# A change to a kernel

A Trainium2 kernel in raw Bass for eight cores. Each change is traced through the code before it is run; then its result is given, and at the end why.

## The inputs

From the reference program:

~~~python
kernel_name = 'mk_dlrm_tower_d1_rec_r8_9e8cac'
~~~

The reference program's inputs, by name, type and shape, before any split over the cores:

~~~text
dense_ctx: float32 [2048, 16]
ids: int32 [2048, 40]
tbl_0: float32 [12500, 32]
tbl_1: float32 [125000, 32]
tbl_2: float32 [12500, 32]
tbl_3: float32 [1250, 32]
tbl_4: float32 [125000, 32]
tbl_5: float32 [1250, 32]
tbl_6: float32 [1000, 32]
tbl_7: float32 [1250, 32]
tbl_8: float32 [1000, 32]
tbl_9: float32 [1250, 32]
tbl_10: float32 [1000, 32]
tbl_11: float32 [1000, 32]
tbl_12: float32 [1000, 32]
tbl_13: float32 [125000, 32]
tbl_14: float32 [125000, 32]
tbl_15: float32 [1000, 32]
tbl_16: float32 [12500, 32]
tbl_17: float32 [12500, 32]
tbl_18: float32 [1250, 32]
tbl_19: float32 [1000, 32]
tbl_20: float32 [12500, 32]
tbl_21: float32 [1000, 32]
tbl_22: float32 [1000, 32]
tbl_23: float32 [1000, 32]
tbl_24: float32 [125000, 32]
tbl_25: float32 [1000, 32]
tbl_26: float32 [12500, 32]
tbl_27: float32 [12500, 32]
tbl_28: float32 [125000, 32]
tbl_29: float32 [12500, 32]
tbl_30: float32 [12500, 32]
tbl_31: float32 [1000, 32]
tbl_32: float32 [1250, 32]
tbl_33: float32 [1000, 32]
tbl_34: float32 [12500, 32]
tbl_35: float32 [12500, 32]
tbl_36: float32 [1000, 32]
tbl_37: float32 [1000, 32]
tbl_38: float32 [12500, 32]
tbl_39: float32 [1000, 32]
W_top1: float32 [32, 512]
b_top1: float32 [512]
W_top2: float32 [512, 256]
b_top2: float32 [256]
W_top3: float32 [256, 1]
L0_rec_W: float32 [780, 32, 32]
L0_rec_dense_w: float32 [780, 16]
L0_rec_dense_b: float32 [16]
L0_rec_gamma: float32 [16]
L0_rec_beta: float32 [16]
~~~

## The kernel

This version passes the check below.

~~~python
from contextlib import ExitStack
import concourse.bass as bass
from concourse import mybir
F32 = mybir.dt.float32
F32R = mybir.dt.float32r
I32 = mybir.dt.int32
U16 = mybir.dt.uint16
ALU = mybir.AluOpType
ACT = mybir.ActivationFunctionType
CORES = 8
P = 128
BATCH = 2048
NB = BATCH // CORES
BT = NB // P
FIELDS = 40
E = 32
D = 16
LN_EPS = 0.001
HID1, HID2 = 512, 256
M1, M2 = HID1 // P, HID2 // P
CF = P // E
CHUNKS = FIELDS // CF
BATCHES = [(J, Is) for J in range(CHUNKS) for Is in [(I, I + 1) if I < J else (I,) for I in range(0, J + 1, 2)]]
OPS = [(J, [(r, I) for r in rs for I in Is if CF * I + r < CF * J + CF - 1]) for J, Is in BATCHES for rs in ((0, 1), (2, 3))]
NO, N_BATCH = len(OPS), len(BATCHES)
FIRST_BATCH = [min(b for b in range(N_BATCH) if BATCHES[b][0] == J) for J in range(CHUNKS)]
UNIT0 = [sum(len(us) for _, us in OPS[:o]) for o in range(NO)]
NU = sum(len(us) for _, us in OPS)
W_BLOCK0 = [J * (J + 1) // 2 for J in range(CHUNKS + 1)]
T_RING, PROD_RING, RED_LAG = 3, 6, 2
def tile_of(o, n):
    return (n + len(OPS[o - 1][1]) * (o % 2)) % CF
TILE_UNITS = [[UNIT0[o] + n for o in range(NO) for n in range(len(OPS[o][1])) if tile_of(o, n) == tile]
              for tile in range(CF)]
HOT_FIELDS = [6, 8, 10, 11, 12, 15, 19, 21, 22, 23, 25, 31, 33, 36, 37, 39, 3, 5, 7, 9]
GATHER_FIELDS = [f for f in range(FIELDS) if f not in HOT_FIELDS]
HOT_CHUNKS = (0, 1, 3, 4, 6)
GATHER_CHUNKS = (2, 5, 7, 8, 9)
HOT_K = {0: 8, 1: 8, 3: 8, 4: 8, 6: 10}
ONES = [(J, k) for J in HOT_CHUNKS for k in range(HOT_K[J])]
ONES_RING = 14
DVE_BEFORE = {
    (0, 0): 0, (0, 1): 0, (0, 2): 0, (0, 3): 0, (0, 4): 0, (0, 5): 0,
    (1, 0): 0, (1, 1): 0, (1, 2): 0, (1, 4): 2, (1, 5): 2, (1, 6): 2,
    (3, 0): 4, (3, 2): 4, (3, 4): 4, (3, 6): 6,
    (4, 0): 7, (4, 2): 8, (4, 3): 9, (4, 5): 10, (4, 6): 10,
    (6, 0): 16, (6, 2): 18, (6, 4): 19, (6, 6): 20, (6, 8): 21,
}
ACT_ONES = [q for q, block in enumerate(ONES) if block not in DVE_BEFORE]
ROW_BLOCKS = max(HOT_K.values())
_FIELDS_OF = {J: (HOT_FIELDS[CF * HOT_CHUNKS.index(J):] if J in HOT_CHUNKS else GATHER_FIELDS[CF * GATHER_CHUNKS.index(J):])[:CF]
              for J in range(CHUNKS)}
ORDER = [f for J in range(CHUNKS) for f in _FIELDS_OF[J]]
TBL0 = {J: sum(CF * HOT_K[i] for i in HOT_CHUNKS if i < J) for J in HOT_CHUNKS}
TBL_BLOCKS = sum(CF * HOT_K[i] for i in HOT_CHUNKS)
W_CHUNKS = [0, 3, 5, 7, 8, CHUNKS]
W_PARTS = [(W_BLOCK0[a], W_BLOCK0[b]) for a, b in zip(W_CHUNKS, W_CHUNKS[1:])]
DW_CHUNKS = [0, 4, 6, 8, CHUNKS]
DW_PARTS = [(UNIT0[2 * FIRST_BATCH[a]], UNIT0[2 * FIRST_BATCH[b]] if b < CHUNKS else NU)
            for a, b in zip(DW_CHUNKS, DW_CHUNKS[1:])]
LOADS = [
    ('idx', 0), ('ids', 0), ('table', 0), ('ids', 1), ('w', 0), ('table', 1), ('dw', 0), ('ids', 3), ('table', 3),
    ('ident', 0), ('w', 1), ('gathered', 2), ('ids', 4), ('table', 4), ('dw', 1), ('ids', 6), ('w', 2), ('table', 6),
    ('gathered', 5), ('dw', 2), ('w', 3), ('gathered', 7), ('w', 4), ('dw', 3), ('const', 0),
]
_COPY_AFTER = [2, 4, 6, 8, 11, 13, 16, 16, 16, 16]
ACT_STEPS = [step for n in range(len(ACT_ONES) + 1)
             for step in [('copy', J) for J in range(CHUNKS) if _COPY_AFTER[J] == n] + [('ones', q) for q in ACT_ONES[n:n + 1]]]
PIECES = {b: [] for b in range(-1, N_BATCH)}
PIECES[-1] = [('pick', ONES.index((0, k))) for k in range(HOT_K[0])]
for _J in range(1, CHUNKS):
    _first, _count = FIRST_BATCH[_J - 1], FIRST_BATCH[_J] - FIRST_BATCH[_J - 1]
    if _J in GATHER_CHUNKS:
        PIECES[FIRST_BATCH[_J] - 1].append(('rows', _J))
    else:
        for _k in range(HOT_K[_J]):
            PIECES[_first + _k * _count // HOT_K[_J]].append(('pick', ONES.index((_J, _k))))
PACE = 640
WARM_START, WARM_STATS, WARM_NORM = 22, 4, 3
def dlrm_tower(nc, dram, y_out):
    with ExitStack() as stack:
        def sb(name, shape, dt=F32):
            return stack.enter_context(nc.sbuf_tensor(name, shape, dt))
        def psum(name, shape):
            return stack.enter_context(nc.psum_tensor(name, shape, F32))
        def sem(name):
            return stack.enter_context(nc.semaphore(name))
        t_ps = psum("t_ps", [P, T_RING, 2, 2, NB])
        h_ps = psum("h_ps", [P, 512])
        plain_ps = psum("plain_ps", [P, 2, NB])
        w = sb("w", [P, W_BLOCK0[CHUNKS], P])
        dw = sb("dw", [P, NU * D])
        n_idx = len(GATHER_FIELDS) * BT
        idx = sb("idx", [P, n_idx + 2 * ROW_BLOCKS], I32)
        row_no = idx[:, n_idx:].bitcast(F32).rearrange("p (s k) -> p s k", s=2)
        x_rows = sb("x_rows", [P, len(GATHER_CHUNKS), BT, P])
        hot_ids = sb("hot_ids", [P, len(HOT_CHUNKS), CF * NB], U16)
        pace = sb("pace", [P, PACE], U16)
        hot_tbl = sb("hot_tbl", [P, TBL_BLOCKS, E])
        hot_ones = sb("hot_ones", [P, ONES_RING, CF, NB])
        one = sb("one", [P, 1])
        x_cols = sb("x_cols", [P, CHUNKS, NB])
        prod = sb("prod", [P, PROD_RING, CF, NB])
        ident = sb("ident", [P, P])
        warm = sb("warm", [P, NB], F32R)
        h_sb = sb("h_sb", [P, NB])
        sel_sb = sb("sel_sb", [P, D])
        sel_t = sb("sel_t", [D, P])
        centre = sb("centre", [D, P])
        sel_c = sb("sel_c", [P, P])
        stats = sb("stats", [P, BT, 6])
        mv = sb("mv", [P, BT, 2])
        eps = sb("eps", [P, 1])
        std = sb("std", [P, BT])
        inv = sb("inv", [P, BT])
        no_use, no_use2 = sb("no_use", [P, 1]), sb("no_use2", [P, 1])
        gamma_sb = sb("gamma_sb", [P, 1])
        cat_t = sb("cat_t", [P, NB])
        y_sb = sb("y_sb", [1, NB])
        b1_sb = sb("b1_sb", [P, M1])
        spare = hot_ones[:].rearrange("p q c b -> p (q c b)")
        a1 = spare[:, 0:M1 * NB].rearrange("p (m b) -> p m b", m=M1)
        a2 = spare[:, M1 * NB:(M1 + M2) * NB].rearrange("p (m b) -> p m b", m=M2)
        scaled, normed = [spare[:, (M1 + M2 + n) * NB:(M1 + M2 + n + 1) * NB] for n in (0, 1)]
        w2_sb = spare[:, 2048:2048 + M1 * HID2].rearrange("p (m h) -> p m h", m=M1)
        w1_sb = spare[:, 3072:3072 + P]
        b2_sb = sb("b2_sb", [P, M2])
        w3_sb = sb("w3_sb", [P, M2])
        s_ids = sem("s_ids")
        s_ident_in = sem("s_ident_in")
        s_dw = [sem(f"s_dw{n}") for n in range(len(DW_PARTS))]
        s_const = sem("s_const")
        s_hot_ids = {J: sem(f"s_hot_ids{J}") for J in HOT_CHUNKS}
        s_hot_tbl = {J: sem(f"s_hot_tbl{J}") for J in HOT_CHUNKS}
        s_ones_dve = sem("s_ones_dve")
        s_ones_act = sem("s_ones_act")
        s_far = sem("s_far")
        s_one = sem("s_one")
        s_pace = sem("s_pace")
        s_picked = sem("s_picked")
        s_w = [sem(f"s_w{n}") for n in range(len(W_PARTS))]
        s_x = {J: sem(f"s_x{J}") for J in GATHER_CHUNKS}
        s_warm = sem("s_warm")
        s_plain = sem("s_plain")
        s_cols = sem("s_cols")
        s_t = sem("s_t")
        s_prod = sem("s_prod")
        s_red = sem("s_red")
        s_ones = sem("s_ones")
        s_h = sem("s_h")
        s_z = sem("s_z")
        s_eps = sem("s_eps")
        s_stats = sem("s_stats")
        s_var = sem("s_var")
        s_inv = sem("s_inv")
        s_centre = sem("s_centre")
        s_sel_c = sem("s_sel_c")
        s_centred = sem("s_centred")
        s_scaled = sem("s_scaled")
        s_inv_cols = sem("s_inv_cols")
        s_normed = sem("s_normed")
        s_std = sem("s_std")
        s_h1 = sem("s_h1")
        s_a1_act = sem("s_a1_act")
        s_a1_dve = sem("s_a1_dve")
        s_h2 = sem("s_h2")
        s_a2_act = sem("s_a2_act")
        s_a2_dve = sem("s_a2_dve")
        s_yps = sem("s_yps")
        s_y = sem("s_y")
        s_out = sem("s_out")
        CONSTS = [(sel_sb[:], "sel"), (sel_t[:], "sel_t"), (centre[:], "centre"), (gamma_sb[:], "gamma"),
                  (cat_t[:], "ctx_in"), (w1_sb, "w1"), (b1_sb[:], "b1"), (w2_sb, "w2"),
                  (b2_sb[:], "b2"), (w3_sb[:], "w3")]
        N_CONST = len(CONSTS)
        GATHERED = 16 * BT * CF
        def slots_of(o):
            n = len(OPS[o][1])
            if len(BATCHES[o // 2][1]) == 1:
                return t_ps[:, o % T_RING, 0:n, 0, :]
            return t_ps[:, o % T_RING].rearrange("p n s b -> p (n s) b")[:, 0:n, :]
        t_banks = t_ps[:].rearrange("p o n s b -> p (o n) (s b)")
        z_ps = plain_ps[:, 0, 0:BT * D].rearrange("p (t d) -> p t d", d=D)
        sel_c_ps = plain_ps[:, 1, 0:P]
        centred_ps = t_banks[:, 0, 0:NB]
        inv_ps = t_banks[:, 1, 0:NB]
        h1_ps = [t_banks[:, 2 + m, 0:NB] for m in range(M1)]
        h2_ps = [[t_banks[:, 0, 0:P], t_banks[:, 1, 0:P]], [h_ps[:, 0:P], plain_ps[:, 0, 0:P]]]
        y_ps = [t_banks[0:1, 2, 0:P], t_banks[0:1, 3, 0:P]]
        block = stack.enter_context(nc.Block())
        def load(step, n):
            if step == 'ids':
                h = HOT_CHUNKS.index(n)
                nc.sync.dma_start(hot_ids[:, h, :],
                                  dram["hot_ids"][h:h + 1, :].to_broadcast([P, CF * NB])).then_inc(s_hot_ids[n], 16)
            elif step == 'gathered':
                nc.sync.wait_ge(s_x[n], GATHERED)
            elif step == 'ident':
                nc.sync.dma_start(ident[:, :], dram["ident"]).then_inc(s_ident_in, 16)
            elif step == 'idx':
                nc.sync.dma_start(idx[:, :], dram["ids_in"]).then_inc(s_ids, 16)
            elif step == 'table':
                b0, b1 = TBL0[n], TBL0[n] + CF * HOT_K[n]
                nc.sync.dma_start(hot_tbl[:, b0:b1, :].rearrange("p b e -> p (b e)"),
                                  dram["hot_tables"][:, b0 * E:b1 * E]).then_inc(s_hot_tbl[n], 16)
            elif step == 'w':
                g0, g1 = W_PARTS[n]
                nc.sync.dma_start(w[:, g0:g1, :].rearrange("p g c -> p (g c)"), dram["w"][:, g0 * P:g1 * P]).then_inc(s_w[n], 16)
            else:
                cols = slice(DW_PARTS[n][0] * D, DW_PARTS[n][1] * D)
                nc.sync.dma_start(dw[:, cols], dram["dw"][:, cols]).then_inc(s_dw[n], 16)
        @block.sync
        def _(sp):
            for step, n in LOADS:
                if step != 'const':
                    load(step, n)
                    continue
                sp.wait_ge(s_picked, len(ONES))
                for dst, src in CONSTS:
                    sp.dma_start(dst, dram[src]).then_inc(s_const, 16)
            sp.wait_ge(s_y, BT)
            sp.dma_start(y_out, y_sb[:, :]).then_inc(s_out, 16)
            sp.wait_ge(s_out, 16)
        @block.gpsimd
        def _(pool):
            pool.wait_ge(s_ids, 16)
            for n, J in enumerate(GATHER_CHUNKS):
                for t in range(BT):
                    for c in range(CF):
                        at = (n * BT + t) * CF + c
                        if at:
                            if at > 1:
                                pool.wait_ge(s_pace, at - 1)
                            nc.gpsimd.memset(pace[:, :], 1).then_inc(s_pace, 1)
                        pool.indirect_dma_start(
                            x_rows[:, n, t, E * c:E * c + E], None, dram[f"tbl_{ORDER[CF * J + c]}"],
                            bass.IndirectOffsetOnAxis(ap=idx[:, at:at + 1], axis=0),
                        ).then_inc(s_x[J], 16)
        @block.scalar
        def _(act):
            def copy_y(t):
                act.wait_ge(s_yps, t + 1)
                nc.scalar.activation(y_sb[:, t * P:t * P + P], y_ps[t], ACT.Copy).then_inc(s_y, 1)
            act.wait_ge(s_one, 1)
            nc.scalar.activation(no_use[:, :], one[:, :], ACT.Abs)
            act.wait_ge(s_ids, 16)
            made = 0
            for step, n in ACT_STEPS:
                if step == 'copy':
                    if n in GATHER_CHUNKS:
                        act.wait_ge(s_plain, sum(J in GATHER_CHUNKS for J in range(n + 1)))
                    else:
                        act.wait_ge(s_picked, ONES.index((n, HOT_K[n] - 1)) + 1)
                    nc.scalar.activation(x_cols[:, n, :], plain_ps[:, 0, :], ACT.Copy).then_inc(s_cols, 1)
                    continue
                J, k = ONES[n]
                if made == 0 or ONES[ACT_ONES[made - 1]][0] != J:
                    act.wait_ge(s_hot_ids[J], 16)
                if n >= ONES_RING:
                    act.wait_ge(s_picked, n + 1 - ONES_RING)
                block = hot_ones[:, n % ONES_RING].rearrange("p c b -> p (c b)")
                nc.scalar.activation(block, hot_ids[:, HOT_CHUNKS.index(J), :], ACT.Abs,
                                     bias=row_no[:, 1, k:k + 1]).then_inc(s_far, 1)
                made += 1
                act.wait_ge(s_far, made)
                nc.scalar.activation(block, block, ACT.Relu, bias=one[:, 0:1], scale=-1.0).then_inc(s_ones_act, 1)
            act.wait_ge(s_const, 16 * N_CONST)
            act.wait_ge(s_eps, 1)
            nc.scalar.activation(no_use2[:, :], eps[:, :], ACT.Sqrt)
            act.wait_ge(s_centre, 1)
            nc.scalar.activation(sel_c[:, :], sel_c_ps, ACT.Copy).then_inc(s_sel_c, 1)
            act.wait_ge(s_red, NO)
            nc.scalar.activation(h_sb[:, :], h_ps[:, 0:NB], ACT.Copy).then_inc(s_h, 1)
            act.wait_ge(s_var, 1)
            nc.scalar.activation(std[:, :], mv[:, :, 1], ACT.Sqrt, bias=eps[:, :]).then_inc(s_std, 1)
            for m in range(0, M1, 2):
                act.wait_ge(s_h1, m + 1)
                nc.scalar.activation(a1[:, m, :], h1_ps[m], ACT.Relu, bias=b1_sb[:, m:m + 1]).then_inc(s_a1_act, 1)
            for t in range(BT):
                act.wait_ge(s_h2, M2 * t + 1)
                nc.scalar.activation(a2[:, 0, t * P:t * P + P], h2_ps[t][0], ACT.Relu,
                                     bias=b2_sb[:, 0:1]).then_inc(s_a2_act, 1)
                if t:
                    copy_y(t - 1)
            copy_y(BT - 1)
        @block.vector
        def _(dve):
            nc.vector.memset(one[:, :], 1.0).then_inc(s_one, 1)
            nc.vector.memset(warm[:, :].bitcast(F32), 1.0).then_inc(s_warm, 1)
            nc.vector.memset(h_ps[:, 0:NB], 1.0).then_inc(s_ones, 1)
            nc.vector.memset(eps[:, :], LN_EPS).then_inc(s_eps, 1)
            def ones(q):
                J, k = ONES[q]
                if k == 0:
                    dve.wait_ge(s_hot_ids[J], 16)
                if q >= ONES_RING:
                    dve.wait_ge(s_picked, q + 1 - ONES_RING)
                nc.vector.tensor_scalar(hot_ones[:, q % ONES_RING].rearrange("p c b -> p (c b)"),
                                        hot_ids[:, HOT_CHUNKS.index(J), :], row_no[:, 0, k:k + 1], None,
                                        ALU.is_equal).then_inc(s_ones_dve, 1)
            dve.wait_ge(s_ids, 16)
            for o, (J, units) in enumerate(OPS):
                n = len(units)
                for block, before in DVE_BEFORE.items():
                    if before == o:
                        ones(ONES.index(block))
                if o == 2 * FIRST_BATCH[J]:
                    dve.wait_ge(s_cols, J + 1)
                dve.wait_ge(s_t, o + 1)
                if o >= PROD_RING:
                    dve.wait_ge(s_red, o + 1 - PROD_RING)
                xj = x_cols[:, J, :].rearrange("p (u b) -> p u b", u=1).to_broadcast([P, n, NB])
                nc.vector.tensor_tensor(prod[:, o % PROD_RING, 0:n, :], slots_of(o), xj, ALU.mult).then_inc(s_prod, 1)
            dve.wait_ge(s_z, 1)
            for t in range(BT):
                last = nc.vector.bn_stats(stats[:, t, :], z_ps[:, t, :])
            last.then_inc(s_stats, 1)
            dve.wait_ge(s_stats, 1)
            for t in range(BT):
                last = nc.vector.bn_aggr(mv[:, t, :], stats[:, t, :])
            last.then_inc(s_var, 1)
            dve.wait_ge(s_const, 16 * N_CONST)
            dve.wait_ge(s_centred, 1)
            nc.vector.tensor_scalar(scaled, centred_ps, gamma_sb[:, 0:1], None, ALU.mult).then_inc(s_scaled, 1)
            dve.wait_ge(s_std, 1)
            nc.vector.reciprocal(inv[:, :], std[:, :]).then_inc(s_inv, 1)
            dve.wait_ge(s_scaled, 1)
            dve.wait_ge(s_inv_cols, 1)
            nc.vector.tensor_tensor(normed, inv_ps, scaled, ALU.mult).then_inc(s_normed, 1)
            for m in range(1, M1, 2):
                dve.wait_ge(s_h1, m + 1)
                nc.vector.tensor_scalar(a1[:, m, :], h1_ps[m], b1_sb[:, m:m + 1], 0.0, ALU.add, ALU.max).then_inc(s_a1_dve, 1)
            for t in range(BT):
                dve.wait_ge(s_h2, M2 * t + 2)
                nc.vector.tensor_scalar(a2[:, 1, t * P:t * P + P], h2_ps[t][1], b2_sb[:, 1:2], 0.0, ALU.add,
                                        ALU.max).then_inc(s_a2_dve, 1)
        @block.tensor
        def _(pe):
            def keep_up(n, spare):
                for _ in range(n):
                    nc.tensor.matmul(spare, warm[:, 0:P], warm[:, :], start=True, stop=True)
            def pick(q):
                J, k = ONES[q]
                if k == 0:
                    pe.wait_ge(s_hot_tbl[J], 16)
                    if J:
                        pe.wait_ge(s_cols, J)
                if (J, k) in DVE_BEFORE:
                    pe.wait_ge(s_ones_dve, sum(block in DVE_BEFORE for block in ONES[:q + 1]))
                else:
                    pe.wait_ge(s_ones_act, ACT_ONES.index(q) + 1)
                for c in range(CF):
                    last = nc.tensor.matmul(plain_ps[E * c:E * c + E, 0, :], hot_tbl[:, TBL0[J] + c * HOT_K[J] + k, :],
                                            hot_ones[:, q % ONES_RING, c, :], start=(k == 0), stop=(k == HOT_K[J] - 1),
                                            tile_position=(0, E * c))
                last.then_inc(s_picked, 1)
            def rows(J):
                if J == GATHER_CHUNKS[0]:
                    pe.wait_ge(s_ident_in, 16)
                pe.wait_ge(s_cols, J)
                pe.wait_ge(s_x[J], GATHERED)
                for t in range(BT):
                    last = nc.tensor.transpose(plain_ps[:, 0, t * P:t * P + P], x_rows[:, GATHER_CHUNKS.index(J), t, :],
                                               ident[:, :])
                last.then_inc(s_plain, 1)
            def interact(b):
                J, Is = BATCHES[b]
                pair = (2 * b, 2 * b + 1)
                for n, (first, _) in enumerate(W_PARTS):
                    if b == FIRST_BATCH[J] and W_BLOCK0[J] == first:
                        pe.wait_ge(s_w[n], 16)
                if J in Is:
                    pe.wait_ge(s_cols, J + 1)
                for slot, I in enumerate(Is):
                    for o in pair:
                        if slot == 0 and o >= T_RING:
                            pe.wait_ge(s_prod, o + 1 - T_RING)
                        mine = [r for r, of in OPS[o][1] if of == I]
                        for r in mine:
                            rows = slice(E * r, E * r + E)
                            last = nc.tensor.matmul(t_ps[:, o % T_RING, r % 2, slot, :], w[rows, W_BLOCK0[J] + I, :],
                                                    x_cols[rows, I, :], start=True, stop=True, tile_position=(E * r, 0))
                        if slot == len(Is) - 1:
                            last.then_inc(s_t, 1)
            def reduce(o):
                pe.wait_ge(s_prod, o + 1)
                if o == 0:
                    pe.wait_ge(s_ones, 1)
                for part, (first, _) in enumerate(DW_PARTS):
                    if UNIT0[o] == first:
                        pe.wait_ge(s_dw[part], 16)
                for n in range(len(OPS[o][1])):
                    u, tile = UNIT0[o] + n, tile_of(o, n)
                    last = nc.tensor.matmul(h_ps[E * tile:E * tile + D, 0:NB], dw[:, u * D:u * D + D],
                                            prod[:, o % PROD_RING, n, :], start=(u == TILE_UNITS[tile][0]),
                                            stop=(u == TILE_UNITS[tile][-1]), tile_position=(0, E * tile))
                last.then_inc(s_red, 1)
            def pieces(b):
                for piece, n in PIECES[b]:
                    if piece == 'pick':
                        pick(n)
                    else:
                        rows(n)
            pe.wait_ge(s_warm, 1)
            keep_up(WARM_START, plain_ps[:, 1, :])
            for b in range(N_BATCH):
                if b == 0:
                    pieces(-1)
                interact(b)
                if b >= RED_LAG:
                    reduce(2 * (b - RED_LAG))
                    reduce(2 * (b - RED_LAG) + 1)
                pieces(b)
            pe.wait_ge(s_const, 16 * N_CONST)
            pe.wait_ge(s_cols, CHUNKS)
            nc.tensor.matmul(sel_c_ps, sel_t[:, :], centre[:, :], start=True, stop=True).then_inc(s_centre, 1)
            for o in range(2 * (N_BATCH - RED_LAG), NO):
                reduce(o)
            def output(t):
                for m in range(M2):
                    pe.wait_ge(s_a2_dve if m else s_a2_act, t + 1)
                    last = nc.tensor.matmul(y_ps[t], w3_sb[:, m:m + 1], a2[:, m, t * P:t * P + P],
                                            start=(m == 0), stop=(m == M2 - 1))
                last.then_inc(s_yps, 1)
            def first_layer(m, values, start):
                rows = slice(2 * D * m, 2 * D * m + 2 * D)
                return nc.tensor.matmul(h1_ps[m], w1_sb[rows, :], values[rows, :], start=start, stop=not start,
                                        tile_position=(2 * D * m, 0))
            for m in range(M1):
                first_layer(m, cat_t, True)
            pe.wait_ge(s_sel_c, 1)
            pe.wait_ge(s_h, 1)
            for t in range(BT):
                last = nc.tensor.matmul(z_ps[:, t, :], h_sb[:, t * P:t * P + P], sel_sb[:, :], start=True, stop=True)
            last.then_inc(s_z, 1)
            nc.tensor.matmul(centred_ps, sel_c[:, :], h_sb[:, :], start=True, stop=True).then_inc(s_centred, 1)
            keep_up(WARM_STATS, h_ps[:, NB:2 * NB])
            pe.wait_ge(s_inv, 1)
            for t in range(BT):
                last = nc.tensor.matmul(inv_ps[:, t * P:t * P + P], inv[:, t:t + 1].to_broadcast([P, P]), ident[:, :],
                                        start=True, stop=True)
            last.then_inc(s_inv_cols, 1)
            keep_up(WARM_NORM, h_ps[:, NB:2 * NB])
            pe.wait_ge(s_normed, 1)
            for m in range(M1):
                first_layer(m, normed, False).then_inc(s_h1, 1)
            for t in range(BT):
                rows = slice(t * P, t * P + P)
                for q in range(M1):
                    if t == 0:
                        pe.wait_ge(s_a1_dve if q % 2 else s_a1_act, q // 2 + 1)
                    for m in range(M2):
                        last = nc.tensor.matmul(h2_ps[t][m], w2_sb[:, q, m * P:m * P + P], a1[:, q, rows],
                                                start=(q == 0), stop=(q == M1 - 1))
                        if q == M1 - 1:
                            last.then_inc(s_h2, 1)
                if t:
                    output(t - 1)
            output(BT - 1)
def kernel(**inputs):
    import numpy as np
    from concourse.bass_utils import run_bass_kernel_spmd
    nc = bass.Bass("TRN2", target_bir_lowering=False)
    x = {n: np.ascontiguousarray(a) for n, a in inputs.items()}
    assert all(x[f"tbl_{f}"].shape[0] <= P * HOT_K[J] for J in HOT_CHUNKS for f in _FIELDS_OF[J])
    ids = x["ids"][:, ORDER].reshape(CORES, BT, P, CHUNKS, CF)
    low = np.ascontiguousarray(ids).view(np.uint16)[..., 0::2]
    low = low.reshape(CORES, BT, P, CHUNKS, CF)
    hot_ids = low[:, :, :, list(HOT_CHUNKS)].transpose(0, 3, 4, 1, 2).reshape(CORES, len(HOT_CHUNKS), CF * NB)
    ids = ids[:, :, :, list(GATHER_CHUNKS)].transpose(0, 2, 3, 1, 4).reshape(CORES, P, len(GATHER_FIELDS) * BT)
    beta = np.broadcast_to(x["L0_rec_beta"].reshape(D, 1), (CORES, D, NB))
    ctx = np.tile(np.concatenate([beta, x["dense_ctx"].reshape(CORES, NB, D).transpose(0, 2, 1)], axis=1), (1, M1, 1))
    pair = {}
    for i in range(FIELDS):
        for j in range(i + 1, FIELDS):
            pair[i, j] = len(pair)
    w = np.zeros((CF, E, W_BLOCK0[CHUNKS], CF, E), np.float32)
    dw_units = np.zeros((CF, NU, D), np.float32)
    for o, (J, units) in enumerate(OPS):
        for n, (r, I) in enumerate(units):
            for c in range(CF):
                if CF * I + r < CF * J + c:
                    a, b = ORDER[CF * I + r], ORDER[CF * J + c]
                    p = pair[min(a, b), max(a, b)]
                    w[r, :, W_BLOCK0[J] + I, c] = x["L0_rec_W"][p] if a < b else x["L0_rec_W"][p].T
                    dw_units[c, UNIT0[o] + n] = x["L0_rec_dense_w"][p]
    dw = np.repeat(dw_units.reshape(CF, NU * D), E, axis=0)
    hot_tables = np.zeros((TBL_BLOCKS, P, E), np.float32)
    for J in HOT_CHUNKS:
        for c, f in enumerate(_FIELDS_OF[J]):
            rows = np.zeros((HOT_K[J] * P, E), np.float32)
            rows[:x[f"tbl_{f}"].shape[0]] = x[f"tbl_{f}"]
            b0 = TBL0[J] + c * HOT_K[J]
            hot_tables[b0:b0 + HOT_K[J]] = rows.reshape(HOT_K[J], P, E)
    hot_tables = hot_tables.transpose(1, 0, 2).reshape(P, TBL_BLOCKS * E)
    row_no = np.arange(P * ROW_BLOCKS, dtype=np.float32).reshape(ROW_BLOCKS, P).T
    row_no = np.ascontiguousarray(np.concatenate([row_no, -row_no], axis=1))
    sel = np.zeros((P, D), np.float32)
    for r in range(CF):
        sel[E * r:E * r + D] = np.eye(D, dtype=np.float32)
    sel[D] = x["L0_rec_dense_b"]
    centre, gamma = np.zeros((D, P), np.float32), np.zeros((P, 1), np.float32)
    for m in range(M1):
        centre[:, 2 * D * m:2 * D * m + D] = np.eye(D) - 1 / D
        gamma[2 * D * m:2 * D * m + D, 0] = x["L0_rec_gamma"].reshape(D)
    shared = {
        **{f"tbl_{f}": x[f"tbl_{f}"] for f in GATHER_FIELDS}, "hot_tables": hot_tables,
        "w": w.reshape(P, -1), "dw": dw, "sel": sel, "sel_t": sel.T, "centre": centre,
        "gamma": gamma,
        "w1": x["W_top1"].reshape(2 * D, M1, P).transpose(1, 0, 2).reshape(P, P), "b1": x["b_top1"].reshape(M1, P).T,
        "w2": x["W_top2"].reshape(M1, P, HID2).transpose(1, 0, 2), "b2": x["b_top2"].reshape(M2, P).T,
        "w3": x["W_top3"].reshape(M2, P).T, "ident": np.eye(P, dtype=np.float32),
    }
    shared = {n: np.ascontiguousarray(a) for n, a in shared.items()}
    by_core = [{**shared, "ids_in": np.ascontiguousarray(np.concatenate([ids[c], row_no.view(np.int32)], axis=1)),
                "hot_ids": np.ascontiguousarray(hot_ids[c]), "ctx_in": np.ascontiguousarray(ctx[c])}
               for c in range(CORES)]
    dram = {n: nc.dram_tensor(f"{n}_dram", a.shape, mybir.dt.from_np(a.dtype), kind="ExternalInput").ap()
            for n, a in by_core[0].items()}
    y = nc.dram_tensor("y", (1, NB), F32, kind="ExternalOutput").ap()
    dlrm_tower(nc, dram, y)
    r = run_bass_kernel_spmd(nc, [{f"{n}_dram": a for n, a in arrays.items()} for arrays in by_core],
                             core_ids=list(range(CORES)))
    return np.concatenate([r.results[c]["y"].reshape(NB, 1) for c in range(CORES)])
~~~

## The check

Each version is built for the chip and then run in the instruction-level simulator with its race detector on. The run must end, and the outputs must be finite and agree with the reference within bounds. A version can fail by a data race, a semaphore race, a deadlock, NaN or inf, wrong values, a read of memory that it has not written, or a refusal by the build. The simulator fills memory that was never written with NaN and refuses most reads of bytes that still belong to an earlier tile. The race detector takes semaphore waits and drains, with what follows from them, as order. Queue order serves between TensorE's matmuls and transposes, except in the row-tile case below; on another engine it does not order a compute instruction's write after an earlier compute instruction's read, whatever the distance. It also counts as data races, when nothing orders them, two engines on one PSUM bank and 32-partition quadrant, reads included; two matmuls from different row tiles of one tiling mode into one bank and quadrant; and two Pool instructions in which different Q7 cores both read or both write the same 16 partitions, the cores being counted from each operand's start partition. A wait on an engine's compute instruction covers its earlier compute instructions. Most reads of SBUF or PSUM bytes last written under another tensor's name are refused, padding included.

## Change 1, to the kernel above

~~~diff
--- before.py
+++ after.py
@@ -5,6 +5,7 @@
 F32R = mybir.dt.float32r
 I32 = mybir.dt.int32
 U16 = mybir.dt.uint16
+BF16 = mybir.dt.bfloat16
 ALU = mybir.AluOpType
 ACT = mybir.ActivationFunctionType
 CORES = 8
@@ -38,7 +39,7 @@
 GATHER_CHUNKS = (2, 5, 7, 8, 9)
 HOT_K = {0: 8, 1: 8, 3: 8, 4: 8, 6: 10}
 ONES = [(J, k) for J in HOT_CHUNKS for k in range(HOT_K[J])]
-ONES_RING = 14
+ONES_RING = 16
 DVE_BEFORE = {
     (0, 0): 0, (0, 1): 0, (0, 2): 0, (0, 3): 0, (0, 4): 0, (0, 5): 0,
     (1, 0): 0, (1, 1): 0, (1, 2): 0, (1, 4): 2, (1, 5): 2, (1, 6): 2,
@@ -46,6 +47,9 @@
     (4, 0): 7, (4, 2): 8, (4, 3): 9, (4, 5): 10, (4, 6): 10,
     (6, 0): 16, (6, 2): 18, (6, 4): 19, (6, 6): 20, (6, 8): 21,
 }
+DVE_SPLIT = {0: 0, 1: 0, 3: 4}
+POOL_SPLIT = {4: 4, 6: 12}
+POOL_PARTS = {J: CF * HOT_K[J] // 8 for J in POOL_SPLIT}
 ACT_ONES = [q for q, block in enumerate(ONES) if block not in DVE_BEFORE]
 ROW_BLOCKS = max(HOT_K.values())
 _FIELDS_OF = {J: (HOT_FIELDS[CF * HOT_CHUNKS.index(J):] if J in HOT_CHUNKS else GATHER_FIELDS[CF * GATHER_CHUNKS.index(J):])[:CF]
@@ -67,7 +71,7 @@
 ACT_STEPS = [step for n in range(len(ACT_ONES) + 1)
              for step in [('copy', J) for J in range(CHUNKS) if _COPY_AFTER[J] == n] + [('ones', q) for q in ACT_ONES[n:n + 1]]]
 PIECES = {b: [] for b in range(-1, N_BATCH)}
-PIECES[-1] = [('pick', ONES.index((0, k))) for k in range(HOT_K[0])]
+PIECES[-1] = [('first', 0)]
 for _J in range(1, CHUNKS):
     _first, _count = FIRST_BATCH[_J - 1], FIRST_BATCH[_J] - FIRST_BATCH[_J - 1]
     if _J in GATHER_CHUNKS:
@@ -97,7 +101,8 @@
         hot_ids = sb("hot_ids", [P, len(HOT_CHUNKS), CF * NB], U16)
         pace = sb("pace", [P, PACE], U16)
         hot_tbl = sb("hot_tbl", [P, TBL_BLOCKS, E])
-        hot_ones = sb("hot_ones", [P, ONES_RING, CF, NB])
+        hot_ones = sb("hot_ones", [P, ONES_RING, CF, NB], BF16)
+        hot_rest = sb("hot_rest", [P, TBL_BLOCKS, E])
         one = sb("one", [P, 1])
         x_cols = sb("x_cols", [P, CHUNKS, NB])
         prod = sb("prod", [P, PROD_RING, CF, NB])
@@ -118,7 +123,7 @@
         cat_t = sb("cat_t", [P, NB])
         y_sb = sb("y_sb", [1, NB])
         b1_sb = sb("b1_sb", [P, M1])
-        spare = hot_ones[:].rearrange("p q c b -> p (q c b)")
+        spare = hot_ones[:].rearrange("p q c b -> p (q c b)").bitcast(F32)
         a1 = spare[:, 0:M1 * NB].rearrange("p (m b) -> p m b", m=M1)
         a2 = spare[:, M1 * NB:(M1 + M2) * NB].rearrange("p (m b) -> p m b", m=M2)
         scaled, normed = [spare[:, (M1 + M2 + n) * NB:(M1 + M2 + n + 1) * NB] for n in (0, 1)]
@@ -132,6 +137,8 @@
         s_const = sem("s_const")
         s_hot_ids = {J: sem(f"s_hot_ids{J}") for J in HOT_CHUNKS}
         s_hot_tbl = {J: sem(f"s_hot_tbl{J}") for J in HOT_CHUNKS}
+        s_rest = {J: sem(f"s_rest{J}") for J in HOT_CHUNKS}
+        s_split = {J: sem(f"s_split{J}") for J in HOT_CHUNKS}
         s_ones_dve = sem("s_ones_dve")
         s_ones_act = sem("s_ones_act")
         s_far = sem("s_far")
@@ -187,6 +194,10 @@
         h1_ps = [t_banks[:, 2 + m, 0:NB] for m in range(M1)]
         h2_ps = [[t_banks[:, 0, 0:P], t_banks[:, 1, 0:P]], [h_ps[:, 0:P], plain_ps[:, 0, 0:P]]]
         y_ps = [t_banks[0:1, 2, 0:P], t_banks[0:1, 3, 0:P]]
+        def halves(tbl):
+            return [tbl[:].bitcast(BF16).rearrange("p b (e two) -> p b e two", two=2)[:, :, :, n] for n in (0, 1)]
+        upper, (low, mid) = halves(hot_tbl)[1], halves(hot_rest)
+        PARTS = (upper, mid, low)
         block = stack.enter_context(nc.Block())
         def load(step, n):
             if step == 'ids':
@@ -224,14 +235,35 @@
         @block.gpsimd
         def _(pool):
             pool.wait_ge(s_ids, 16)
+            paced = 0
+            def hold_apart(gap):
+                nonlocal paced
+                for J, first in POOL_SPLIT.items():
+                    part, n = gap - first, POOL_PARTS[J]
+                    if not 0 <= part < 2 * n:
+                        continue
+                    if part == 0:
+                        pool.wait_ge(s_hot_tbl[J], 16)
+                    b0 = TBL0[J] + 8 * (part % n)
+                    b = slice(b0, b0 + 8)
+                    if part < n:
+                        nc.gpsimd.tensor_tensor(hot_rest[:, b, :], hot_tbl[:, b, :], upper[:, b, :],
+                                                ALU.subtract).then_inc(s_rest[J], 1)
+                    else:
+                        pool.wait_ge(s_rest[J], part - n + 1)
+                        nc.gpsimd.tensor_tensor(low[:, b, :], hot_rest[:, b, :], mid[:, b, :],
+                                                ALU.subtract).then_inc(s_split[J], 1)
+                    return
+                if paced:
+                    pool.wait_ge(s_pace, paced)
+                nc.gpsimd.memset(pace[:, :], 1).then_inc(s_pace, 1)
+                paced += 1
             for n, J in enumerate(GATHER_CHUNKS):
                 for t in range(BT):
                     for c in range(CF):
                         at = (n * BT + t) * CF + c
                         if at:
-                            if at > 1:
-                                pool.wait_ge(s_pace, at - 1)
-                            nc.gpsimd.memset(pace[:, :], 1).then_inc(s_pace, 1)
+                            hold_apart(at - 1)
                         pool.indirect_dma_start(
                             x_rows[:, n, t, E * c:E * c + E], None, dram[f"tbl_{ORDER[CF * J + c]}"],
                             bass.IndirectOffsetOnAxis(ap=idx[:, at:at + 1], axis=0),
@@ -298,12 +330,21 @@
                 nc.vector.tensor_scalar(hot_ones[:, q % ONES_RING].rearrange("p c b -> p (c b)"),
                                         hot_ids[:, HOT_CHUNKS.index(J), :], row_no[:, 0, k:k + 1], None,
                                         ALU.is_equal).then_inc(s_ones_dve, 1)
+            def split(J):
+                b = slice(TBL0[J], TBL0[J] + CF * HOT_K[J])
+                dve.wait_ge(s_hot_tbl[J], 16)
+                nc.vector.tensor_tensor(hot_rest[:, b, :], hot_tbl[:, b, :], upper[:, b, :], ALU.subtract).then_inc(s_rest[J], 1)
+                dve.wait_ge(s_rest[J], 1)
+                nc.vector.tensor_tensor(low[:, b, :], hot_rest[:, b, :], mid[:, b, :], ALU.subtract).then_inc(s_split[J], 1)
             dve.wait_ge(s_ids, 16)
             for o, (J, units) in enumerate(OPS):
                 n = len(units)
-                for block, before in DVE_BEFORE.items():
-                    if before == o:
-                        ones(ONES.index(block))
+                for J_hot in HOT_CHUNKS:
+                    for block, before in DVE_BEFORE.items():
+                        if block[0] == J_hot and before == o:
+                            ones(ONES.index(block))
+                    if DVE_SPLIT.get(J_hot) == o:
+                        split(J_hot)
                 if o == 2 * FIRST_BATCH[J]:
                     dve.wait_ge(s_cols, J + 1)
                 dve.wait_ge(s_t, o + 1)
@@ -339,21 +380,35 @@
             def keep_up(n, spare):
                 for _ in range(n):
                     nc.tensor.matmul(spare, warm[:, 0:P], warm[:, :], start=True, stop=True)
-            def pick(q):
+            def pick(q, parts=(0, 1, 2)):
                 J, k = ONES[q]
-                if k == 0:
+                if k == 0 and parts[0] == 0:
                     pe.wait_ge(s_hot_tbl[J], 16)
                     if J:
                         pe.wait_ge(s_cols, J)
-                if (J, k) in DVE_BEFORE:
-                    pe.wait_ge(s_ones_dve, sum(block in DVE_BEFORE for block in ONES[:q + 1]))
-                else:
-                    pe.wait_ge(s_ones_act, ACT_ONES.index(q) + 1)
-                for c in range(CF):
-                    last = nc.tensor.matmul(plain_ps[E * c:E * c + E, 0, :], hot_tbl[:, TBL0[J] + c * HOT_K[J] + k, :],
-                                            hot_ones[:, q % ONES_RING, c, :], start=(k == 0), stop=(k == HOT_K[J] - 1),
-                                            tile_position=(0, E * c))
-                last.then_inc(s_picked, 1)
+                if parts[0] == 0:
+                    if (J, k) in DVE_BEFORE:
+                        pe.wait_ge(s_ones_dve, sum(block in DVE_BEFORE for block in ONES[:q + 1]))
+                    else:
+                        pe.wait_ge(s_ones_act, ACT_ONES.index(q) + 1)
+                for part in parts:
+                    if k == 0 and part:
+                        n = POOL_PARTS.get(J, 1)
+                        if part == 1:
+                            pe.wait_ge(s_rest[J], n)
+                        else:
+                            pe.wait_ge(s_split[J], n)
+                    for c in range(CF):
+                        last = nc.tensor.matmul(plain_ps[E * c:E * c + E, 0, :],
+                                                PARTS[part][:, TBL0[J] + c * HOT_K[J] + k, :],
+                                                hot_ones[:, q % ONES_RING, c, :], start=(k == 0 and part == 0),
+                                                stop=(k == HOT_K[J] - 1 and part == 2), tile_position=(0, E * c))
+                if parts[-1] == 2:
+                    last.then_inc(s_picked, 1)
+            def pick_first():
+                for part in range(3):
+                    for q in range(HOT_K[0]):
+                        pick(q, (part,))
             def rows(J):
                 if J == GATHER_CHUNKS[0]:
                     pe.wait_ge(s_ident_in, 16)
@@ -397,7 +452,9 @@
                 last.then_inc(s_red, 1)
             def pieces(b):
                 for piece, n in PIECES[b]:
-                    if piece == 'pick':
+                    if piece == 'first':
+                        pick_first()
+                    elif piece == 'pick':
                         pick(n)
                     else:
                         rows(n)
~~~

### Trace

1. The hunks in order.
 - Adds `BF16`; `ONES_RING` goes 14 to 16.
 - Adds `DVE_SPLIT`, `POOL_SPLIT = {4: 4, 6: 12}` and `POOL_PARTS`, which is 32//8 = 4 for J=4 and 40//8 = 5 for J=6.
 - `PIECES[-1]` becomes one `('first', 0)`.
 - `hot_ones` becomes bf16; new fp32 `hot_rest`; `spare` is bitcast to F32.
 - New semaphores `s_rest[J]` and `s_split[J]`.
 - New 16-bit views `upper`, `mid`, `low`.
 - Pool's pacing memsets become `hold_apart`, which in some gaps runs a subtract and may wait on `s_hot_tbl[J]`.
 - Vector gets `split(J)` for chunks 0, 1, 3 and a regrouped loop over ones.
 - TensorE `pick` makes three passes; `pick_first` orders chunk 0 by part.
 - `LOADS` appears in no hunk.

2. Space. `hot_ones` was 14·1024·4 = 57344 bytes per partition and is now 16·1024·2 = 32768. `hot_rest` adds 168·32·4 = 21504. The sum is 54272, below the old 57344, so the total shrinks.

3. Does `spare` still hold its tenants? 16·1024 bf16 elements are 8192 fp32. The last user is `w1_sb` at 3072:3200, and the views stay within the `hot_ones` name. The const DMAs wait `s_picked >= 42`. Each q increments once, when `parts[-1] == 2`: eight times in `pick_first` and 34 times in later picks. The count holds.

4. Do bf16 ones lose exactness? ScalarE writes |id − row| as bf16. Zero stays 0, one stays 1, and larger integers may round but never fall below 1. `Relu` of 1 − x then gives 1 or 0 exactly. `is_equal` gives 1 or 0. No damage.

5. Is the split numerically right? `halves(...)[1]` is the high half of each fp32 word, a truncated bf16 with 8 significant bits. `hot_tbl - upper` leaves at most 16 bits. `mid` is the top half of that word, and the remainder has at most 8 bits, which bf16 holds. The remainder is written to `low`, the low half of the very word being read, at the same element, and `mid` stays intact. Three passes sum to the fp32 value in PSUM.

6. Accumulation flags. For chunk 0, `start` is true only at k=0, part 0, and `stop` at k=7, part 2. Each c writes its own quadrant through column tile (0, 32c). The PSUM skill page has a start clear bits per bank and quadrant, so the four groups do not touch each other. The copy waits `s_picked >= 8`, reached only in part 2 at q=7.

7. Does TensorE read `mid` while `low` is being written? Part 1 waits only for `s_rest[J]`, and the second subtract may still be running. The bytes are disjoint: bytes 2–3 of each word against bytes 0–1. A byte-exact detector sees no overlap; one working by span would. This stays a small doubt.

8. Vector order. At o=0: six blocks of chunk 0, `split(0)`, three blocks of chunk 1, `split(1)`. At o=4: (3,0), (3,2), (3,4), with q = 16, 18, 20, wait picked 1, 3, 5, which `pick_first` supplies, then `split(3)` waits for table 3. TensorE reaches pick (3,0) in `PIECES[2]`, after `interact(2)`, whose largest need is `s_prod >= 3`, met from ops 0..3. The order of ones still matches the order of `ONES`, so the `s_ones_dve` thresholds agree. The larger ring only loosens waits.

9. Pool, first trips. at=0: gather, no gap. at=1: `hold_apart(0)`. For J=4, part = 0 − 4 = −4, skipped; for J=6, −12, skipped; memset, paced=1. Gaps 1, 2, 3 before at=2, 3, 4 are memsets as well. Five gathers are issued, giving `s_x[2]` at most 80.

10. Pool at at=5 (n=0, t=1, c=1): `hold_apart(4)`. For J=4, part = 0 and n = 4, so `if part == 0: pool.wait_ge(s_hot_tbl[J], 16)` runs with J=4. Who issues table 4, and when?

11. Only `load('table', 4)` on SP increments `s_hot_tbl[4]`. The `LOADS` order is: `('table', 3), ('ident', 0), ('w', 1), ('gathered', 2), ('ids', 4), ('table', 4)`. The `gathered` step executes `nc.sync.wait_ge(s_x[n], GATHERED)` with n=2 and GATHERED = 16·2·4 = 128. That value needs all eight gathers of chunk 2, at=0..7.

12. Pool has issued at=0..4 only, and the gathers at=5, 6, 7 come after its wait. SP sits at `s_x[2] >= 128` with 80 available; Pool sits at `s_hot_tbl[4] >= 16` with 0. Could another instruction raise either? `s_x[2]` is raised only by Pool's indirect DMAs with J=2, and `s_hot_tbl[4]` only by that SP load. Each engine waits in its own instruction stream, so neither can skip ahead. The cycle closes on every schedule.

13. Downstream: TensorE in `rows(2)` waits `s_x[2] >= 128` and stops too, then ScalarE's copy 2, and Vector at `s_cols >= 3`. No output DMA is issued.

14. Remaining place, J=6: gap 12 is before at=13, inside chunk 5. Table 6 precedes `('gathered', 5)` in `LOADS`, so that pair would be fine on its own. The second-phase waits `s_rest[J] >= part - n + 1` refer to earlier Pool instructions, and every operand starts at partition 0, so the cores match.

15. Weighing: the interleaved-half access of step 7 is only a possibility. The SP/Pool cycle is certain after five gathers. The forecast is that the run should stop in a deadlock, with Pool waiting for table 4 and SP for the gathers of chunk 2.

Verdict before the run: it deadlocks (chance of passing: 3 in 100).

### Result

The version deadlocked.

~~~text
DeadlockException: Deadlock detected!
simulate(): machine quiescent with 5 timeline(s) still parked — deadlock:
  Core 0: PL waits for SP, SP waits for PL.
  Core 0: PL is stuck at I-104 (EventSemaphore, just before kernel.py:250): s_hot_tbl4 (Sem115) is 0 and must be >= 16. SP I-59 (DMACopy, kernel.py:215) would add 16, but comes 2 instructions after I-57, where SP is stuck.
  Core 0: SP is stuck at I-57 (EventSemaphore, just before kernel.py:205): s_x2 (Sem138) is 80 and must be >= 128. PL I-107 (DMACopy, kernel.py:267) would add 16, but comes 3 instructions after I-104, where PL is stuck; 2 more instructions would add to it.
  Core 0: DVE is stuck at I-398 (EventSemaphore, just before kernel.py:354): s_cols (Sem145) is 2 and must be >= 3. ACT I-270 (Activation, kernel.py:286) would add 1, but comes 1 instruction after I-269, where ACT is stuck; 7 more instructions would add to it.
  Core 0: ACT is stuck at I-269 (EventSemaphore, just before kernel.py:286): s_plain (Sem144) is 0 and must be >= 1. PE I-876 (Matmult, kernel.py:418) would add 1, but comes 2 instructions after I-874, where PE is stuck; 4 more instructions would add to it.
  Core 0: PE is stuck at I-874 (EventSemaphore, just before kernel.py:418): s_x2 (Sem138) is 80 and must be >= 128. PL I-107 (DMACopy, kernel.py:267) would add 16, but comes 3 instructions after I-104, where PL is stuck; 2 more instructions would add to it.
~~~

## Trying a fix

Steps 10 to 12 found this: PL I-104 is the gap-4 wait on `s_hot_tbl4`, SP I-57 is `('gathered', 2)` with `s_x2` at 80 of 128, and SP I-59 is table 4. The repair lets SP issue that load before its wait; `POOL_SPLIT` stays.

~~~diff
--- before.py
+++ after.py
@@ -65,5 +65,5 @@
 LOADS = [
     ('idx', 0), ('ids', 0), ('table', 0), ('ids', 1), ('w', 0), ('table', 1), ('dw', 0), ('ids', 3), ('table', 3),
-    ('ident', 0), ('w', 1), ('gathered', 2), ('ids', 4), ('table', 4), ('dw', 1), ('ids', 6), ('w', 2), ('table', 6),
+    ('ident', 0), ('w', 1), ('ids', 4), ('table', 4), ('gathered', 2), ('dw', 1), ('ids', 6), ('w', 2), ('table', 6),
     ('gathered', 5), ('dw', 2), ('w', 3), ('gathered', 7), ('w', 4), ('dw', 3), ('const', 0),
 ]
~~~

Table 4 now follows no SP wait, so Pool passes gap 4 and issues gathers 5 to 7. Table 6 needs only chunk 2's gathers, all issued before gap 12. Destinations, semaphores and space are unchanged. The remaining risk is what the deadlock hid: for chunks 3, 4 and 6, TensorE reading `mid` while `low` is written in the same words, and the Pool subtracts with a strided bf16 operand. The bytes are disjoint, so a pass is likely. Chance of passing: 83 in 100.

The patched version passed the check.

The run confirms that the cycle is gone and that the hidden risks, the read of `mid` beside the write of `low` for chunks 3, 4 and 6 and Pool's strided subtracts, pass the check; the patched version was not run on a chip. The patch cures the fault and leaves `POOL_SPLIT` whole. It gives up holding `('ids', 4)` and `('table', 4)` back until chunk 2's gathers have landed. The move of `('ids', 4)` was not tested alone.

## Why change 1 failed

Each engine meets its waits in program order, so two streams that each wait ahead of the other's increment never move. The rule comes from the engines' own instruction streams. Before the change Pool waited for one SP load only, `s_ids`, which `LOADS` issues first; its pacing waits on `s_pace` counted Pool's own memsets, so SP's `gathered` steps could always be met.

A chip would hang too: the Trainium skill's page "Debugging Trainium Hangs" lists an unsatisfiable set of semaphore waits as a cause, and nothing in the cycle depends on the simulator (not run).

The trace in hindsight. The verdict was right. Steps 10 to 12 decided it, and step 13's parked engines match the message as well. Step 7's doubt, TensorE reading `mid` while `low` may still be written, is settled for the detector only: the patched version keeps `pe.wait_ge(s_rest[J], n)` for part 1 and was accepted. Step 14's view of J=6 holds: the patched version keeps its first part at gap 12, with table 6 still ahead of `('gathered', 5)`, and the run ended.

To carry over. When a wait on a load is added to an engine that also issues gathers, find that load in the issuing queue and check whether an earlier wait there needs gathers that stand behind the new wait.
